# A change to a kernel

A Trainium2 kernel in raw Bass. Each change is traced through the code before it is run; then its result is given, and at the end why.

## The inputs

The reference program's inputs, by name, type and shape:

~~~text
x: float32 [4, 256, 256]
ctx_2048: float32 [4, 256, 256]
itok_BxS_13_99985: int32 [4, 256]
L0_attn_Wq: float32 [256, 256]
L0_attn_Wk: float32 [256, 256]
L0_attn_Wv: float32 [256, 256]
L0_attn_Wo: float32 [256, 256]
L0_xattn_gamma: float32 []
L0_ffn_w_up: float32 [512, 256]
L0_ffn_w_down: float32 [256, 512]
L1_attn_Wq: float32 [256, 32, 64]
L1_attn_bq: float32 [32, 64]
L1_attn_Wk: float32 [256, 8, 64]
L1_attn_bk: float32 [8, 64]
L1_attn_Wv: float32 [256, 8, 64]
L1_attn_bv: float32 [8, 64]
L1_attn_Wo: float32 [32, 64, 256]
L1_attn_bo: float32 [256]
L1_attn_sinks: float32 [32]
L1_ffn_gate_w: float32 [32, 256]
L1_ffn_Wg: float32 [32, 256, 96]
L1_ffn_Wu: float32 [32, 256, 96]
L1_ffn_Wd: float32 [32, 96, 256]
L1_ffn_cWg: float32 [16, 256, 128]
L1_ffn_cWu: float32 [16, 256, 128]
L1_ffn_cWd: float32 [16, 128, 256]
~~~

## The kernel

This version passes the check below. Parts that the changes do not touch are left out, as marked.

~~~python
import numpy as np
import concourse.bass as bass
from concourse import mybir
from contextlib import ExitStack
F32 = mybir.dt.float32
F32R = mybir.dt.float32r
BF16 = mybir.dt.bfloat16
U32 = mybir.dt.uint32
ALU = mybir.AluOpType
ACT = mybir.ActivationFunctionType
AX = mybir.AxisListType
B, S, D = 4, 256, 256
P = 128
NT = B * S // P
KD = D // P
H0, DK0 = 16, 16
HX, DX = 8, 32
I0 = 512
H1, HKV, D1 = 32, 8, 64
NQ1, NKV1 = H1 * D1, HKV * D1
NE, INTER = 32, 96
NC, CINTER = 16, 128
TOPK = 4
# ... lines 24 to 32 left out
MAGIC = 12582912.0
def need(eng, sem, value):
    if not (isinstance(value, int) and value <= 0):
        eng.wait_ge(sem, value)
# ... lines 37 to 41 left out
    def link(self, ins):
        self.n += 1
        ins.then_inc(self.sem, 1)
        self.eng.wait_ge(self.sem, self.n)
class Store:
    def __init__(self, nc, stack, passing=True):
        self.nc, self.stack, self.passing = nc, stack, passing
    def sb(self, name, shape, dt=F32):
        return self.stack.enter_context(self.nc.sbuf_tensor(name, shape, dt))
    def ps(self, name, shape, dt=F32):
        return self.stack.enter_context(self.nc.psum_tensor(name, shape, dt))
# ... lines 53 to 62 left out
class Norm:
    def __init__(self, nc, consts, st, name, R=None):
        self.nc = nc
        self.R = st.sb(name + "_R", [P, NT, D]) if R is None else R
        self.stats = st.sb(name + "_stats", [P, NT, 6])
        self.mv = st.sb(name + "_mv", [P, NT, 2])
        self.std = st.sb(name + "_std", [P, NT])
        self.rstd = st.sb(name + "_rstd", [P, NT])
        self.eps = consts["eps"]
        self.has_var = st.sem(name + "_has_var")
        self.has_std = st.sem(name + "_has_std")
        self.chain_sem = st.sem(name + "_dve")
        self.normed = st.sem(name + "_normed")
    def begin(self, dve):
        self.chain = Chain(dve, self.chain_sem)
    def stat(self, t, last=None):
        self.chain.link(self.nc.vector.bn_stats(self.stats[:, t, :], self.R[:, t, :]))
        done = self.nc.vector.bn_aggr(self.mv[:, t, :], self.stats[:, t, :])
        if t == NT - 1 if last is None else last:
            done.then_inc(self.has_var, 1)
    def stats_of(self, tiles):
        for t in tiles:
            done = self.nc.vector.bn_stats(self.stats[:, t, :], self.R[:, t, :])
        self.chain.link(done)
        for t in tiles:
            done = self.nc.vector.bn_aggr(self.mv[:, t, :], self.stats[:, t, :])
        done.then_inc(self.has_var, 1)
    def root(self, act):
        act.wait_ge(self.has_var, 1)
        self.nc.scalar.activation(self.std[:, :], self.mv[:, :, 1], ACT.Sqrt,
                                  bias=self.eps[:, 0:1]).then_inc(self.has_std, 1)
    def apply(self, dve, out):
        dve.wait_ge(self.has_std, 1)
        self.chain.link(self.nc.vector.reciprocal(self.rstd[:, :], self.std[:, :]))
        for t in range(NT):
            self.nc.vector.tensor_scalar(out[:, t, :], self.R[:, t, :], self.mv[:, t, 0:1],
                                         self.rstd[:, t:t + 1], ALU.subtract,
                                         ALU.mult).then_inc(self.normed, 1)
def staggered(stages, count=NT):
    for time in range(count + len(stages) - 1):
# ... lines 103 to 107 left out
        self.TU = st.sb("TU", [P, KD, I0], BF16)
        self.TD = st.sb("TD", [P, I0 // P, D], BF16)
        self.scale = st.sb("w_scale", [P, 2])
def project_0(nc, c, XT, W0, QT, KT, V, WU, WD, identb, ternary, loads, load_w0, load_rest):
    QK = 4 * P
    with ExitStack() as stack:
        st = Store(nc, stack)
        ps = st.ps("p0_ps", [P, 2, 512])
# ... lines 116 to 125 left out
        rot = st.sem("p0_rot")
# ... lines 127 to 139 left out
        def _(pe):
# ... lines 141 to 150 left out
            for t in range(NT):
                pe.wait_ge(loads["xT%d" % (t // 4)], 16)
# ... lines 153 to 161 left out
                    nc.tensor.matmul(psV[:, 1, D:D + 2], c["ones"], wabs[:, :], start=True,
                                     stop=True).then_inc(w_mean, 1)
# ... lines 164 to 173 left out
        def _(dve):
# ... lines 175 to 193 left out
            nc.vector.tensor_copy(identb[:], c["ident"])
            for t in range(NT):
                dve.wait_ge(made, t + 1)
                need(dve, roped, 2 * (t - 1))
                nc.vector.tensor_tensor(T1[:, t % 2, :].rearrange("p (r j) -> p r j", j=8),
                                        ps[:, t % 2, :].rearrange("p (r j) -> p r j", j=8),
                                        c["cos0"][:, t % 2, :].unsqueeze(1).to_broadcast([P, 64, 8]),
                                        ALU.mult).then_inc(rot, 1)
                out = T2[:, t % 2, :].rearrange("p (a e h j) -> p e a h j", a=2, e=2, h=H0)
                src = ps[:, t % 2, :].rearrange("p (a e h j) -> p e a h j", a=2, e=2, h=H0)
                for e in range(2):
                    nc.vector.tensor_tensor(
                        out[:, e], src[:, 1 - e],
                        c["sin0"][:, t % 2, e, :].unsqueeze(1).unsqueeze(1).to_broadcast([P, 2, H0, 8]),
                        ALU.mult).then_inc(rot, 1)
# ... lines 209 to 219 left out
        def _(pool):
# ... lines 221 to 223 left out
            for t in range(NT):
                pool.wait_ge(rot, 3 * (t + 1))
# ... lines 226 to 234 left out
        def _(act):
# ... lines 236 to 244 left out
            for t in range(NT):
                act.wait_ge(v_made, t + 1)
                out = V.rearrange("p (b g) k (h d) -> p b g k h d", g=4, h=4)[:, t // 2, :, t % 2, :, 0:DK0]
                nc.scalar.activation(out, psV[:, t % 2, 0:D].rearrange("p (g h d) -> p g h d", g=4, h=4),
                                     ACT.Copy).then_inc(v_kept, 1)
# ... lines 250 to 260 left out
        self.unit = []
# ... lines 262 to 275 left out
def layer_0(nc, c, X, QT, KT, V, AT, WO0, CTX, CT, GM, loads):
    plan = Layer0Plan()
    LT, slots = plan.LAG, plan.slots
    steps = slots + LT + 7
    with ExitStack() as stack:
        st = Store(nc, stack)
        R = st.sb("l0_R", [P, NT, D])
# ... lines 283 to 290 left out
        mv = st.sb("l0_mv", [P, 2, NT, 2])
        var = st.sb("l0_var", [P, 2, NT])
        rstd = st.sb("l0_rstd", [P, 2, NT])
# ... lines 294 to 303 left out
        def _(pe):
# ... lines 305 to 323 left out
            def turn(t):
                pe.wait_ge(s["normed"], t + 1)
# ... lines 326 to 332 left out
                            last = nc.tensor.transpose(psT[:, u, at:at + P], p, c["ident"])
                        else:
                            last = nc.tensor.matmul(psT[:, u, at:at + P], p, c["ident"], start=True, stop=True)
                    last.then_inc(s["turned"], 1)
            def mix(t):
                i, kt = t // 2, t % 2
                kind, b, g = plan.groups[i]
                if kt == 0:
                    pe.wait_ge(s["copied_a"], 2 * i + 2)
                    pe.wait_ge(s["copied_v"], 2 * i + 2)
                    need(pe, s["stored"], plan.unit[i] - 1)
                    if kind == "cross" and i == 0:
                        pe.wait_ge(loads["ctxT"], 16)
                for n in range(4):
                    rows = slice(n * 32, (n + 1) * 32)
                    if kind == "self":
                        v, at = V[:, 4 * b + g, kt, rows], kt * P
                        p = PT[:, i % 2, n, 0:S] if kt == 0 else PT[:, i % 2, n, S:S + P]
                    else:
                        v, at = CT[:, b, kt, g * P + n * 32:g * P + (n + 1) * 32], 0
                        p = PT[:, i % 2, n, kt * S:(kt + 1) * S]
                    last = nc.tensor.matmul(psO[rows, plan.unit[i] % 2, at:S], v, p,
                                            start=(kt == 0), stop=(kt == 1), skip_group_check=True)
                if kt == 1:
                    last.then_inc(s["mixed"], 1)
            def output(i):
                b, unit = plan.output_at[i]
                if b == 0:
                    pe.wait_ge(loads["wo0"], 16)
                pe.wait_ge(s["stored"], unit)
# ... lines 363 to 367 left out
                last.then_inc(s["mixed"], 1)
# ... lines 369 to 382 left out
        def _(dve):
            link = Chain(dve, s["chain"]).link
            def peak(t):
# ... lines 386 to 394 left out
                else:
                    for n in range(4):
                        nc.vector.tensor_tensor_reduce(
                            out=Sm[:, t % 2, n, :], in0=psS[:, 2 * (t % 2) + n // 2, n % 2, :],
                            in1=c["nothing"], scale=-INV_SQRT32, scalar=3.0e38, op0=ALU.add, op1=ALU.min,
                            accum_out=nm[:, t % 2, n:n + 1]).then_inc(s["maxed"], 1)
            def invert(t):
                dve.wait_ge(s["expd"], 4 * t + 4)
                need(dve, s["normed"], t - 1)
                nc.vector.reciprocal(rd[:, t % 2, :], den[:, t % 2, :]).then_inc(s["recip"], 1)
            def keep(t):
                dve.wait_ge(s["turned"], 2 * t + 2)
                i = t // 2
                if i >= 2:
                    dve.wait_ge(s["mixed"], plan.unit[i - 2] + 1)
                w = plan.width(t)
                nc.vector.tensor_copy(PT[:, i % 2, 2 * (t % 2) + 1, 0:w], psT[:, 1, 0:w]).then_inc(s["copied_v"], 1)
            def store(i):
                kind, b, g = plan.groups[i]
                unit = plan.unit[i]
                dve.wait_ge(s["mixed"], unit + 1)
                if kind == "self":
                    nc.vector.tensor_copy(AT[:, 4 * b + g, :], psO[:, unit % 2, 0:S]).then_inc(s["stored"], 1)
                else:
                    if b == 0 and g == 0:
                        dve.wait_ge(loads["gamma"], 16)
                    last = nc.vector.scalar_tensor_tensor(
                        out=R[:, 2 * b + g, :], in0=psO[:, unit % 2, 0:S], scalar=GM[:, 0:1], in1=X[:, 2 * b + g, :],
                        op0=ALU.mult, op1=ALU.add)
                    last.then_inc(s["stored"], 1)
                    if g == 1:
                        dve.wait_ge(s["stored"], unit + 1)
                        measure(1, b)
            def take(i):
                b, unit = plan.output_at[i]
                if b == 0:
                    dve.wait_ge(loads["x"], 16)
                dve.wait_ge(s["mixed"], unit + 1)
                nc.vector.tensor_tensor(R[:, 2 * b:2 * b + 2, :], psO[:, unit % 2, :].rearrange("p (t d) -> p t d", t=2),
                                        X[:, 2 * b:2 * b + 2, :], ALU.add).then_inc(s["stored"], 1)
                dve.wait_ge(s["stored"], unit + 1)
                measure(0, b)
            def measure(which, b):
                for t in (2 * b, 2 * b + 1):
                    last = nc.vector.bn_stats(stats[:, t, :], R[:, t, :])
                link(last)
                for t in (2 * b, 2 * b + 1):
                    last = nc.vector.bn_aggr(mv[:, which, t, :], stats[:, t, :])
                last.then_inc(s["has_var"], 1)
                roots.append((which, b))
            def apply(which, b):
                dve.wait_ge(s["has_rstd"], roots.index((which, b)) + 1)
                for t in (2 * b, 2 * b + 1):
                    nc.vector.tensor_scalar(X[:, t, :], R[:, t, :], mv[:, which, t, 0:1], rstd[:, which, t:t + 1],
                                            ALU.subtract, ALU.mult).then_inc(s["cross_x" if which else "self_x"], 1)
            due = {}
            for t in range(steps):
# ... lines 452 to 457 left out
                if t in due:
                    apply(*due[t])
# ... lines 460 to 468 left out
                if 0 <= m < slots and m % 2 == 0 and m // 2 in plan.output_at:
                    take(m // 2)
                    due[t + 2] = (0, plan.output_at[m // 2][0])
        @block.scalar
        def _(act):
            def exps(t):
                need(act, s["turned"], 2 * (t - 3))
                need(act, s["recip"], t - 1)
                for n in range(4):
                    act.wait_ge(s["maxed"], 4 * t + n + 1)
                    n_keys = plan.keys(t, n % 2)
                    nc.scalar.activation(Pr[:, t % 4, n, 0:n_keys], Sm[:, t % 2, n, 0:n_keys], ACT.Exp,
                                         bias=nm[:, t % 2, n:n + 1], scale=-1.0, accum_out=den[:, t % 2, n:n + 1]).then_inc(s["expd"], 1)
            def keep(t):
                act.wait_ge(s["turned"], 2 * t + 1)
                i = t // 2
                if i >= 2:
                    act.wait_ge(s["mixed"], plan.unit[i - 2] + 1)
                w = plan.width(t)
                nc.scalar.activation(PT[:, i % 2, 2 * (t % 2), 0:w], psT[:, 0, 0:w], ACT.Copy).then_inc(s["copied_a"], 1)
# ... lines 489 to 494 left out
        def _(pool):
            link = Chain(pool, s["rooted"]).link
            def norm(t):
                pool.wait_ge(s["recip"], t + 1)
                parts = ((0, P), (1, S)) if plan.kind(t) == "self" else ((None, S),)
                for qt, n_keys in parts:
# ... lines 501 to 503 left out
                        p, r, n = Pr[:, t % 4, qt::2, 0:n_keys], rd[:, t % 2, qt::2], 2
                    last = pool.tensor_tensor(p, p, r.unsqueeze(2).to_broadcast([P, n, n_keys]), ALU.mult)
                last.then_inc(s["normed"], 1)
            def root(n):
                which, b = roots[n]
                pool.wait_ge(s["has_var"], n + 1)
                tiles = slice(2 * b, 2 * b + 2)
                link(pool.tensor_tensor(var[:, which, tiles], mv[:, which, tiles, 1],
                                        c["eps"].to_broadcast([P, 2]), ALU.add))
                pool.tensor_tensor(rstd[:, which, tiles], var[:, which, tiles], c["power"].to_broadcast([P, 2]),
                                   ALU.pow).then_inc(s["has_rstd"], 1)
            at = {}
            for n, (which, b) in enumerate(roots):
                step = (2 * [i for i, o in plan.output_at.items() if o[0] == b][0] + LT + 3 if which == 0
                        else 2 * plan.groups.index(("cross", b, 1)) + LT + 4)
                at.setdefault(step, []).append(n)
            for t in range(steps):
                if t < slots:
                    norm(t)
                for n in at.get(t + 1, []):
                    root(n)
class Order:
    def __init__(self, st):
        self.index = st.sb("or_index", [P, NSORT, 2], U32)
        self.owner = st.sb("or_owner", [1, NOWN], mybir.dt.int32)
def feed_forward_0(nc, c, X, HAD, ternary, loads):
# ... lines 530 to 739 stand in the diff
    with ExitStack() as stack:
        st = Store(nc, stack)
        E = B
        T = one[:, 0:4096].rearrange("p (i a n) -> p i a n", i=2, a=4)
        EO = one[:, 4096:7168].rearrange("p (i e n) -> p i e n", i=3, e=2)
        XT = one[:, 7168:9216].rearrange("p (k n) -> p k n", k=KD)
        Sm = one[:, 0:2056].rearrange("p (i n k) -> p i n k", i=2, n=4)
        Pr = one[:, 2056:6168].rearrange("p (i n k) -> p i n k", i=4, n=4)
        PT = one[:, 6168:10264].rearrange("p (g n) -> p g n", g=2)
        nm = st.sb("a1_nm", [P, 2, 4])
        den = st.sb("a1_den", [P, 2, 4])
        rd = st.sb("a1_rd", [P, 2, 4])
        ln = Norm(nc, c, st, "o1", R=one[:, 0:NT * D].rearrange("p (t d) -> p t d", t=NT))
        warm = st.sb("a1_warm", [P, 2])
        tf = st.sb("or_tf", [P, NT])
        ge = st.sb("or_ge", [P, NT, E + 1])
        own = st.sb("or_own", [P, NT, E])
        sums = st.sb("or_sums", [P, 2, 2 * NT, E])
        ends = st.sb("or_ends", [P, 2, 2 * E])
        full = st.sb("or_full", [P, E])
        first = st.sb("or_first", [P, E])
        slot = st.sb("or_slot", [P, NT, E])
        pos = st.sb("or_pos", [P, NT])
        tile = st.sb("or_tile", [P, NT])
        place = st.sb("or_place", [P, NT])
        over = st.sb("or_over", [NOWN, E])
# ... lines 766 to 769 left out
        ps = st.ps("a1_ps", [P, 3, 2, 512])
        ends_ps = st.ps("a1_psO", [P, 2, 512])
        psX = ends_ps[:, 0, :].rearrange("p (k s) -> p k s", k=KD)
        psT = ps[:, 1].rearrange("p u (k s) -> p u k s", k=2)
        psR, psN, psP = ps[:, 1, 0, :], ps[:, 1, 1, :], ends_ps[:, 0, :]
        xT = st.sem("p1_xT")
# ... lines 776 to 788 left out
        normed = st.sem("a1_normed")
# ... lines 790 to 792 left out
        mixed = st.sem("a1_mixed")
# ... lines 794 to 797 left out
        jobs = [(n, g) for n in range(2) for g in range(PAIRS1)]
        LAST = len(jobs)
# ... lines 800 to 804 left out
        def landed(i):
            return 16 * sum(copies(g) for m, (n, g) in enumerate(jobs) if m <= i and m % 3 == i % 3)
# ... lines 807 to 814 left out
        def move(queue, e, moved):
            for i, (n, g) in enumerate(jobs):
# ... lines 817 to 826 left out
        def psS(t):
            return ps[:, 2 if t % 2 == 0 else 0].rearrange("p u (q k) -> p u q k", q=2)
        def psY(t):
            return ps[:, 2 if t % 4 < 2 else 0, t % 2, 0:D]
# ... lines 831 to 836 left out
        def keep_rows(queue, t):
            queue.wait_ge(ln.normed, t + 1)
            queue.dma_start(unsorted[t * P:(t + 1) * P], X[:, t, :]).then_inc(stored, 16)
        @block.sync
        def _(sp):
# ... lines 842 to 844 left out
            sp.wait_ge(mixed, GROUPS)
# ... lines 846 to 849 left out
        def _(pe):
            def turn_x(r):
                need(pe, xk, r)
                for k in range(KD):
                    for t in range(2):
                        last = nc.tensor.transpose(psX[:, k, t * P:(t + 1) * P],
                                                   X[:, 2 * r + t, k * P:(k + 1) * P], c["ident"][:, :])
                last.then_inc(xT, 1)
# ... lines 858 to 885 left out
            def turn(t):
                pe.wait_ge(normed, t + 1)
# ... lines 888 to 899 left out
            def mix(g, kt):
                if kt == 0:
                    pe.wait_ge(copied_a, 2 * g + 2)
                    pe.wait_ge(copied_v, 2 * g + 2)
                    need(pe, kept, g - 1)
                if g == 0:
                    pe.wait_ge(v_kept, NT)
                halves = PT[:, g % 2, :].rearrange("p (h k n) -> p h k n", h=2, k=2)
                for h in range(2):
                    last = nc.tensor.matmul(ends_ps[h * D1:(h + 1) * D1, g % 2, :], V[:, g, kt, :],
                                            halves[:, h, kt, :], start=(kt == 0), stop=(kt == 1))
                if kt == 1:
                    last.then_inc(mixed, 1)
# ... lines 913 to 931 left out
                nc.tensor.matmul(psR[:, 0:NT * E], c["before"], mine, start=True, stop=True)
                nc.tensor.matmul(psR[:, NT * E:2 * NT * E], c["ones"], mine, start=True,
                                 stop=True).then_inc(s["ranked"], 1)
# ... lines 935 to 937 left out
                nc.tensor.matmul(psN[0:1, 0:NOWN], owner[:, 0:1], c["ident"][0:NOWN, 0:NOWN],
                                 start=True, stop=True).then_inc(s["rowed"], 1)
# ... lines 940 to 989 left out
        def _(dve):
# ... lines 991 to 1017 left out
            def reverse(t):
                dve.wait_ge(expd, 4 * t + 4)
                need(dve, normed, t - 1)
                nc.vector.reciprocal(rd[:, t % 2, :], den[:, t % 2, :]).then_inc(recip, 1)
# ... lines 1022 to 1027 left out
            def store(g):
                dve.wait_ge(mixed, g + 1)
# ... lines 1030 to 1033 left out
            def own_experts():
# ... lines 1035 to 1042 left out
                nc.vector.tensor_tensor(own[:, :, :], ge[:, :, 0:E], ge[:, :, 1:E + 1],
                                        ALU.subtract).then_inc(s["own"], 1)
# ... lines 1045 to 1048 left out
            def take(t):
                dve.wait_ge(s["made"], t + 1)
                nc.vector.tensor_tensor(ln.R[:, t, :], psY(t), X[:, t, :], ALU.add).then_inc(s["taken"], 1)
                dve.wait_ge(s["taken"], t + 1)
                ln.stat(t)
            def positions():
# ... lines 1055 to 1059 left out
                a, step = 0, 1
                while step < NT:
                    link(nc.vector.tensor_tensor(sums[:, 1 - a, NT:, :], sums[:, a, NT:, :],
                                                 sums[:, a, NT - step:2 * NT - step, :], ALU.add))
                    a, step = 1 - a, 2 * step
# ... lines 1065 to 1069 left out
                b, step = 0, 1
                while step < E:
                    link(nc.vector.tensor_tensor(ends[:, 1 - b, E:], ends[:, b, E:],
                                                 ends[:, b, E - step:2 * E - step], ALU.add))
                    b, step = 1 - b, 2 * step
# ... lines 1075 to 1084 left out
                nc.vector.tensor_reduce(owner[:, 0:1], over[:, :], AX.X, ALU.add).then_inc(s["owned"], 1)
# ... lines 1086 to 1090 left out
                for out, width, of, done in ((in_tile, NSORT + 1, tile, "located"), (in_place, P, place, "placed")):
                    nc.vector.tensor_tensor(out[:, :, :],
                                            c["slots"][:, 0:width].unsqueeze(1).to_broadcast([P, NT, width]),
                                            of[:, :].unsqueeze(2).to_broadcast([P, NT, width]),
                                            ALU.is_equal).then_inc(s[done], 1)
# ... lines 1096 to 1141 left out
        def _(act):
            def exps(t):
# ... lines 1144 to 1150 left out
                for n in range(4):
                    act.wait_ge(maxed, 4 * t + n + 1)
                    nc.scalar.activation(Pr[:, t % 4, n, :], Sm[:, t % 2, n, :], ACT.Exp, bias=nm[:, t % 2, n:n + 1],
                                         scale=-1.0, accum_out=den[:, t % 2, n:n + 1]).then_inc(expd, 1)
            def keep(t):
# ... lines 1156 to 1160 left out
                nc.scalar.activation(turned_to(t // 2, 2 * (t % 2)), psT[:, 0, :, :],
                                     ACT.Copy).then_inc(copied_a, 1)
            for r in range(4):
                act.wait_ge(xT, r + 1)
                nc.scalar.activation(XT[:, :, 2 * r * P:(2 * r + 2) * P], psX[:, :, :], ACT.Copy).then_inc(xk, 1)
# ... lines 1166 to 1177 left out
        def _(pool):
# ... lines 1179 to 1183 left out
            def norm(t):
# ... lines 1185 to 1208 left out
def token_experts(nc, c, X, CT, GW, tiles, order, load_weights, loads, unsorted, stored, mixed, rows, in_rows):
    with ExitStack() as stack:
        st = Store(nc, stack)
        G = NT // 2
        xg = st.sb("te_xg", [P, NSORT, D])
        xt = st.sb("te_xt", [P, 2, KD, P])
# ... lines 1215 to 1219 left out
        R = st.sb("te_R", [P, NT, D + 2])
        std = st.sb("te_std", [P, NT])
        rstd = st.sb("te_rstd", [P, NT])
        zT = st.sb("te_zT", [P, 2, 2, KD, P])
        warm = st.sb("te_warm", [P, 2])
        psX = st.ps("te_psX", [P, 2, 512])
        psH = st.ps("te_psH", [P, 2, 512])
        psA = st.ps("te_psA", [P, 512])
        psY = st.ps("te_psY", [P, 2, 512])
# ... lines 1229 to 1256 left out
        def _(pe):
# ... lines 1258 to 1269 left out
            def x_turn(k):
                pe.wait_ge(gathered[k], 16)
                need(pe, s["xt"], k - 1)
                for kk in range(KD):
                    last = nc.tensor.transpose(psX[:, k % 2, kk * P:(kk + 1) * P],
                                               xg[:, k, kk * P:(kk + 1) * P], c["ident"][:, :])
                last.then_inc(s["xT"], 1)
            def up(k):
                pe.wait_ge(s["xt"], k + 1)
                need(pe, s["a"], k - 1)
                by_owner(psH[:, k % 2, 0:D], xt[:, k % 2], k).then_inc(s["h"], 1)
# ... lines 1281 to 1287 left out
            def down(k):
                pe.wait_ge(s["at"], k + 1)
                need(pe, s["taken"], k - 1)
                by_owner(psY[:, k % 2, 0:D], aT[:, k % 2], k).then_inc(s["down"], 1)
# ... lines 1292 to 1311 left out
        def _(act):
            def keep_xt(k):
                act.wait_ge(s["xT"], k + 1)
                need(act, s["h"], k - 1)
                nc.scalar.activation(xt[:, k % 2], psX[:, k % 2, 0:D].rearrange("p (k t) -> p k t", k=KD),
                                     ACT.Copy).then_inc(s["xt"], 1)
# ... lines 1318 to 1327 left out
            def root(g):
                act.wait_ge(back[g], 16)
                nc.scalar.activation(std[:, 2 * g:2 * g + 2], R[:, 2 * g:2 * g + 2, D + 1], ACT.Sqrt,
                                     bias=c["eps"][:, 0:1]).then_inc(s["std"], 1)
# ... lines 1332 to 1357 left out
        def _(dve):
# ... lines 1359 to 1363 left out
            def take(k):
                dve.wait_ge(s["down"], k + 1)
                nc.vector.tensor_tensor(y[:, k, 0:D], psY[:, k % 2, 0:D], xg[:, k, :],
                                        ALU.add).then_inc(s["taken"], 1)
                dve.wait_ge(s["taken"], k + 1)
                nc.vector.bn_stats(stats[:, k, :], y[:, k, 0:D]).then_inc(s["stat"], 1)
                dve.wait_ge(s["stat"], k + 1)
                nc.vector.bn_aggr(y[:, k, D:D + 2], stats[:, k, :]).then_inc(s["mixed"], 1)
# ... lines 1372 to 1381 left out
def route(nc, c, tiles):
    with ExitStack() as stack:
        st = Store(nc, stack)
        PAIRS = TOPK * NT
# ... lines 1386 to 1390 left out
        lg, sc, ex, sel = tiles.lg, tiles.sc, tiles.ex, tiles.sel
        picked = st.sb("ro_picked", [P, TOPK, NT, NE])
        chosen = st.sb("ro_chosen", [P, NT, NE], BF16)
        before = st.sb("ro_before", [P, P], BF16)
        ones = st.sb("ro_ones", [P, P], BF16)
        full = st.sb("ro_full", [P, NE])
# ... lines 1397 to 1408 left out
        psR = st.ps("ro_psR", [P, 512])
# ... lines 1410 to 1459 left out
        def _(dve):
# ... lines 1461 to 1484 left out
            a, step = 0, 1
            while step < NE:
                link(nc.vector.tensor_tensor(ends[:, 1 - a, pad:], ends[:, a, pad:],
                                             ends[:, a, pad - step:pad + NE - step], ALU.add))
                a, step = 1 - a, 2 * step
# ... lines 1490 to 1557 left out
    def take(self, spare):
        n = NT * NE
        self.lg, self.sc, self.ex = (spare[:, i * n:(i + 1) * n].rearrange("p (t e) -> p t e", t=NT) for i in range(3))
        self.sel = spare[:, 3 * n:(3 + TOPK) * n].rearrange("p (k t e) -> p k t e", k=TOPK, t=NT)
def experts(nc, c, X, CT, tiles, W, rows, in_rows, pairs, out, loads):
    with ExitStack() as stack:
        st = Store(nc, stack)
        xg = st.sb("ex_xg", [P, 4, D])
        xt = st.sb("ex_xt", [P, 2, KD, P])
# ... lines 1567 to 1577 left out
        ln = Norm(nc, c, st, "co", R=W.residual())
        shift = st.sb("co_shift", [P, NT])
        diag = W.diagonals()
        psX = st.ps("ex_psX", [P, 2, 512])
# ... lines 1582 to 1725 left out
                nc.tensor.matmul(summed[n], c["ident"], X[:, t, :], start=True, stop=False)
# ... lines 1727 to 1830 left out
            def stat(t, last=False):
                link(nc.vector.bn_stats(ln.stats[:, t, :], source[t]))
                done = nc.vector.bn_aggr(ln.mv[:, t, :], ln.stats[:, t, :])
                if last:
                    done.then_inc(ln.has_var, 1)
# ... lines 1836 to 1861 left out
def decoder(nc, x, xT, ctx, ctxT, tok, w0, wo0, gamma, wu, wd, had, w1, bqk, bv, wo1, bo1, sinks, gate,
            w_in, w_out, c_in, c_out, table, out):
    stack = ExitStack()
    with stack:
        Store.spent.clear()
        top = Store(nc, stack, passing=False)
        X = top.sb("X", [P, NT, D])
        TB = top.sb("table", [P, sum(TABLE.values())])
        identb = top.sb("identb", [P, P], BF16)
# ... lines 1871 to 1874 left out
        tiles = Tiles(top)
        loads = {n: top.sem("load_" + n) for n in (
            "x", "xT0", "xT1", "w0", "consts", "ctx", "ctxT", "tok", "gamma", "wo0", "wff", "had", "w1",
            "bias1", "wo1", "sinks", "bo1", "gate", "w_in", "c_in", "w_out", "c_out")}
# ... lines 1879 to 1882 left out
        mixed = nc.dram_tensor("mixed", (NT * P, D + 2), F32, kind="Internal").ap()
# ... lines 1884 to 1905 left out
            HAD = l0.sb("HAD", [P, KD, D])
# ... lines 1907 to 1943 left out
        W = Weights(room, spare[:, 0:NC * D])
# ... lines 1945 to 1998 left out
        ident=np.eye(P), ones=np.ones((P, P)),
# ... lines 2000 to 2007 left out
    had = np.array([[1.0]], f)
    while had.shape[0] < D:
        had = np.block([[had, had], [had, -had]])
# ... lines 2011 to 2021 left out
    table, had = constants()
# ... lines 2023 to 2037 left out
def kernel(**inputs):
# ... lines 2039 to 2042 left out
    for name, a in arrays_of(inputs).items():
        a = np.ascontiguousarray(a)
        arrays["in_" + name] = a
        args.append(nc.dram_tensor("in_" + name, a.shape, mybir.dt.from_np(a.dtype), kind="ExternalInput").ap())
# ... lines 2047 to 2050 left out
~~~

## The check

Each version is built for the chip and then run in the instruction-level simulator with its race detector on. The run must end, and the outputs must be finite and agree with the reference within bounds. A version can fail by a data race, a semaphore race, a deadlock, NaN or inf, wrong values, a read of memory that it has not written, or a refusal by the build. The simulator fills memory that was never written with NaN and refuses most reads of bytes that still belong to an earlier tile.

## Change 1, to the kernel above

~~~diff
--- before.py
+++ after.py
@@ -530,210 +530,288 @@
     with ExitStack() as stack:
         st = Store(nc, stack)
         TU, TD, wsc = ternary.TU, ternary.TD, ternary.scale
-        xt = st.sb("ff_xt", [P, KD, P])
-        q1 = st.sb("ff_q1", [P, D])
-        q1b = st.sb("ff_q1b", [P, D], BF16)
-        q1T = st.sb("ff_q1T", [P, KD, P], BF16)
-        hr = st.sb("ff_hr", [P, I0])
-        h = st.sb("ff_h", [P, I0])
-        hT = st.sb("ff_hT", [P, 4, P])
-        z = st.sb("ff_z", [P, 2, 4, P])
-        half = st.sb("ff_half", [P, 4, P])
-        full = st.sb("ff_full", [P, 2, 4, P])
-        q2 = st.sb("ff_q2", [P, I0])
-        q2b = st.sb("ff_q2b", [P, I0], BF16)
-        q2T = st.sb("ff_q2T", [P, 4, P], BF16)
+        PAIRS, MIXES = NT // 2, ((0, 1), (2, 3), (4, 5), (6,), (7,))
+        xt = st.sb("ff_xt", [P, PAIRS, 2, KD, P])
+        q1 = st.sb("ff_q1", [P, PAIRS, 2, D])
+        q1b = st.sb("ff_q1b", [P, PAIRS, 2, D], BF16)
+        q1T = st.sb("ff_q1T", [P, PAIRS, 2, KD, P], BF16)
+        hr = st.sb("ff_hr", [P, 2, I0])
+        h = st.sb("ff_h", [P, 2, I0])
+        hT = st.sb("ff_hT", [P, 2, 4, P])
+        z = st.sb("ff_z", [P, NT, 4, P])
+        half = st.sb("ff_half", [P, 2, 4, P])
+        full = st.sb("ff_full", [P, NT, 4, P])
+        q2 = st.sb("ff_q2", [P, NT, I0])
+        q2b = st.sb("ff_q2b", [P, NT, I0], BF16)
+        q2T = st.sb("ff_q2T", [P, 2, 4, P], BF16)
         am = st.sb("ff_am", [P, 2, NT])
-        m1 = st.sb("ff_m1", [P, 2, NT])
+        m = st.sb("ff_m", [P, 2, NT])
         rc = st.sb("ff_rc", [P, 2, NT])
         sc = st.sb("ff_sc", [P, 2, NT])
         dq = st.sb("ff_dq", [P, 2, NT])
-        psX = st.ps("ff_psX", [P, 512])
-        psR = st.ps("ff_psR", [P, 512])
+        unit = st.sb("ff_unit", [P, NT])
+        warm = st.sb("ff_warm", [P, 1])
+        psXH = st.ps("ff_psXH", [P, 2, 512])
+        psR = st.ps("ff_psR", [P, 4, 512])
         psQ = st.ps("ff_psQ", [P, 1024], BF16)
         psU = st.ps("ff_psU", [P, 512])
-        psH = st.ps("ff_psH", [P, 4, P])
-        psR2 = st.ps("ff_psR2", [P, 512])
-        psQ2 = st.ps("ff_psQ2", [P, 1024], BF16)
-        psY = st.ps("ff_psY", [P, 512])
+        psQ2 = psR[:, 2, :].bitcast(BF16)
+        psY = psR[:, 3, 0:D]
         ln = Norm(nc, c, st, "ff")
         s = {n: st.sem("ff_" + n) for n in (
             "xT", "xt", "rot", "q1", "q1b", "q1T", "q1Tc", "up", "hr", "h",
             "hT", "hTc", "rot2", "rot2c", "mixed", "pool", "q2", "q2b", "q2T", "q2Tc", "down", "taken")}
         ident, identb = c["ident"], c["identb"]
-        def in_slots(steps):
-            for n in range(NT + 8):
-                for step, lag in steps:
-                    if 0 <= n - lag < NT:
-                        step(n - lag)
         rd0 = 1.0 / 16.0
         rd1 = c["rsqrt512"]
         block = stack.enter_context(nc.Block())
         @block.tensor
         def _(pe):
-            pe.wait_ge(loads["had"], 16)
-            def x_turn(t):
-                need(pe, s["xt"], t)
-                for k in range(KD):
-                    last = nc.tensor.transpose(psX[:, k * P:(k + 1) * P],
-                                               X[:, t, k * P:(k + 1) * P], ident[:, :])
+            def x_turn(p):
+                need(pe, s["xt"], p - 1)
+                for i in range(2):
+                    for k in range(KD):
+                        last = nc.tensor.transpose(psXH[:, p % 2, (2 * i + k) * P:(2 * i + k + 1) * P],
+                                                   X[:, 2 * p + i, k * P:(k + 1) * P], ident[:, :])
                 last.then_inc(s["xT"], 1)
-            def rotate(t):
-                pe.wait_ge(s["xt"], t + 1)
-                need(pe, s["q1"], t)
-                for k in range(KD):
-                    last = nc.tensor.matmul(psR[:, 0:D], xt[:, k, :], HAD[:, k, 0:D],
-                                            start=(k == 0), stop=(k == KD - 1))
+            def rotate(p):
+                pe.wait_ge(s["xt"], p + 1)
+                if p == 0:
+                    pe.wait_ge(loads["had"], 16)
+                for i in range(2):
+                    for k in range(KD):
+                        last = nc.tensor.matmul(psR[:, p, i * D:(i + 1) * D], xt[:, p, i, k, :], HAD[:, k, 0:D],
+                                                start=(k == 0), stop=(k == KD - 1))
                 last.then_inc(s["rot"], 1)
-            def q_turn(t):
-                pe.wait_ge(s["q1b"], t + 1)
-                need(pe, s["q1Tc"], t)
-                for k in range(KD):
-                    last = nc.tensor.transpose(psQ[:, k * P:(k + 1) * P],
-                                               q1b[:, k * P:(k + 1) * P], identb[:, :])
+            def q_turn(p):
+                pe.wait_ge(s["q1b"], p + 1)
+                need(pe, s["q1Tc"], p)
+                for i in range(2):
+                    for k in range(KD):
+                        last = nc.tensor.transpose(psQ[:, (2 * i + k) * P:(2 * i + k + 1) * P],
+                                                   q1b[:, p, i, k * P:(k + 1) * P], identb[:, :])
                 last.then_inc(s["q1T"], 1)
             def up(t):
-                pe.wait_ge(s["q1Tc"], t + 1)
+                pe.wait_ge(s["q1Tc"], t // 2 + 1)
                 need(pe, s["hr"], t)
                 for k in range(KD):
-                    last = nc.tensor.matmul(psU[:, :], q1T[:, k, :], TU[:, k, :],
+                    last = nc.tensor.matmul(psU[:, :], q1T[:, t // 2, t % 2, k, :], TU[:, k, :],
                                             start=(k == 0), stop=(k == KD - 1))
                 last.then_inc(s["up"], 1)
             def h_turn(t):
                 pe.wait_ge(s["h"], t + 1)
-                need(pe, s["hTc"], t)
+                if t < 2:
+                    pe.wait_ge(s["xt"], PAIRS)
+                need(pe, s["hTc"], t - 1)
                 for k in range(4):
-                    last = nc.tensor.transpose(psH[:, k, :], h[:, k * P:(k + 1) * P], ident[:, :])
+                    last = nc.tensor.transpose(psXH[:, t % 2, k * P:(k + 1) * P], h[:, t % 2, k * P:(k + 1) * P],
+                                               ident[:, :])
                 last.then_inc(s["hT"], 1)
             def rotate2(t):
                 pe.wait_ge(s["hTc"], t + 1)
-                need(pe, s["rot2c"], t)
+                if t < 2:
+                    pe.wait_ge(s["q1"], t + 1)
+                need(pe, s["rot2c"], t - 1)
                 for k in range(4):
-                    last = nc.tensor.matmul(psR2[:, k * P:(k + 1) * P], hT[:, k, :], HAD[:, 0, 0:P],
+                    last = nc.tensor.matmul(psR[:, t % 2, k * P:(k + 1) * P], hT[:, t % 2, k, :], HAD[:, 0, 0:P],
                                             start=True, stop=True)
                 last.then_inc(s["rot2"], 1)
             def q2_turn(t):
                 pe.wait_ge(s["q2b"], t + 1)
+                if t == 0:
+                    pe.wait_ge(s["q1"], 3)
                 need(pe, s["q2Tc"], t)
                 for k in range(4):
-                    last = nc.tensor.transpose(psQ2[:, k * P:(k + 1) * P],
-                                               q2b[:, k * P:(k + 1) * P], identb[:, :])
+                    last = nc.tensor.transpose(psQ2[:, k * P:(k + 1) * P], q2b[:, t, k * P:(k + 1) * P],
+                                               identb[:, :])
                 last.then_inc(s["q2T"], 1)
             def down(t):
                 pe.wait_ge(s["q2Tc"], t + 1)
+                if t == 0:
+                    pe.wait_ge(s["q1"], 4)
                 need(pe, s["taken"], t)
                 for k in range(4):
-                    last = nc.tensor.matmul(psY[:, 0:D], q2T[:, k, :], TD[:, k, :],
+                    last = nc.tensor.matmul(psY, q2T[:, t % 2, k, :], TD[:, k, :],
                                             start=(k == 0), stop=(k == 3))
                 last.then_inc(s["down"], 1)
-            in_slots([(rotate, 1), (x_turn, 0), (rotate2, 5), (h_turn, 4), (up, 3), (q_turn, 2), (down, 8),
-                      (q2_turn, 7)])
+            x_turn(0)
+            x_turn(1)
+            rotate(0)
+            x_turn(2)
+            rotate(1)
+            x_turn(3)
+            rotate(2)
+            rotate(3)
+            for n in range(NT + 2):
+                if n < NT:
+                    if n % 2 == 0:
+                        q_turn(n // 2)
+                    up(n)
+                if 0 <= n - 1 < NT:
+                    h_turn(n - 1)
+                if 0 <= n - 2:
+                    rotate2(n - 2)
+            q2_turn(0)
+            for t in range(NT):
+                if t + 1 < NT:
+                    q2_turn(t + 1)
+                down(t)
         @block.scalar
         def _(act):
-            def keep_xt(t):
-                act.wait_ge(s["xT"], t + 1)
-                need(act, s["rot"], t)
-                nc.scalar.activation(xt[:, :, :], psX[:, 0:D].rearrange("p (k t) -> p k t", k=KD),
+            def keep_xt(p):
+                act.wait_ge(s["xT"], p + 1)
+                nc.scalar.activation(xt[:, p].rearrange("p i k t -> p (i k t)"), psXH[:, p % 2, :],
                                      ACT.Copy).then_inc(s["xt"], 1)
-            def round1(t):
-                act.wait_ge(s["q1"], t + 1)
-                need(act, s["q1T"], t)
-                nc.scalar.activation(q1b[:, :], q1[:, :], ACT.Copy, bias=-MAGIC).then_inc(s["q1b"], 1)
-            def keep_q1(t):
-                act.wait_ge(s["q1T"], t + 1)
-                need(act, s["up"], t)
-                nc.scalar.activation(q1T[:, :, :], psQ[:, 0:D].rearrange("p (k t) -> p k t", k=KD),
+            def round1(p):
+                act.wait_ge(s["q1"], p + 1)
+                nc.scalar.activation(q1b[:, p], q1[:, p], ACT.Copy, bias=-MAGIC).then_inc(s["q1b"], 1)
+            def keep_q1(p):
+                act.wait_ge(s["q1T"], p + 1)
+                nc.scalar.activation(q1T[:, p].rearrange("p i k t -> p (i k t)"), psQ[:, 0:4 * P],
                                      ACT.Copy).then_inc(s["q1Tc"], 1)
-            def relu(t):
-                act.wait_ge(s["up"], t + 1)
-                nc.scalar.activation(hr[:, :], psU[:, :], ACT.Relu,
-                                     scale=dq[:, 0, t:t + 1]).then_inc(s["hr"], 1)
+            def square(t):
                 act.wait_ge(s["hr"], t + 1)
-                need(act, s["hT"], t)
-                nc.scalar.activation(h[:, :], hr[:, :], ACT.Square).then_inc(s["h"], 1)
+                need(act, s["hT"], t - 1)
+                nc.scalar.activation(h[:, t % 2, :], hr[:, t % 2, :], ACT.Square).then_inc(s["h"], 1)
             def keep_h(t):
                 act.wait_ge(s["hT"], t + 1)
-                need(act, s["rot2"], t)
-                nc.scalar.activation(hT[:, :, :], psH[:, :, :], ACT.Copy).then_inc(s["hTc"], 1)
+                need(act, s["rot2"], t - 1)
+                nc.scalar.activation(hT[:, t % 2].rearrange("p k t -> p (k t)"), psXH[:, t % 2, :],
+                                     ACT.Copy).then_inc(s["hTc"], 1)
             def keep_rot2(t):
                 act.wait_ge(s["rot2"], t + 1)
-                need(act, s["mixed"], t - 1)
-                nc.scalar.activation(z[:, t % 2], psR2.rearrange("p (b n) -> p b n", b=4),
+                nc.scalar.activation(z[:, t].rearrange("p k t -> p (k t)"), psR[:, t % 2, :],
                                      ACT.Copy).then_inc(s["rot2c"], 1)
             def round2(t):
                 act.wait_ge(s["q2"], t + 1)
-                need(act, s["q2T"], t)
-                nc.scalar.activation(q2b[:, :], q2[:, :], ACT.Copy, bias=-MAGIC).then_inc(s["q2b"], 1)
+                nc.scalar.activation(q2b[:, t], q2[:, t], ACT.Copy, bias=-MAGIC).then_inc(s["q2b"], 1)
             def keep_q2(t):
                 act.wait_ge(s["q2T"], t + 1)
-                need(act, s["down"], t)
-                nc.scalar.activation(q2T[:, :, :], psQ2[:, 0:I0].rearrange("p (k t) -> p k t", k=4),
+                need(act, s["down"], t - 1)
+                nc.scalar.activation(q2T[:, t % 2].rearrange("p k t -> p (k t)"), psQ2[:, 0:I0],
                                      ACT.Copy).then_inc(s["q2Tc"], 1)
-            in_slots([(keep_xt, 0), (keep_rot2, 5), (keep_h, 4), (relu, 3), (keep_q1, 2), (keep_q2, 7),
-                      (round1, 1), (round2, 6)])
-            ln.root(act)
+            def root(n, tiles):
+                act.wait_ge(ln.has_var, n + 1)
+                nc.scalar.activation(ln.std[:, tiles], ln.mv[:, tiles, 1], ACT.Sqrt,
+                                     bias=c["eps"][:, 0:1]).then_inc(ln.has_std, 1)
+            nc.scalar.activation(warm[:, 0:1], c["ones"][:, 0:1], ACT.Sqrt)
+            for p in range(PAIRS):
+                keep_xt(p)
+            round1(0)
+            keep_q1(0)
+            square(0)
+            round1(1)
+            square(1)
+            keep_h(0)
+            keep_q1(1)
+            for n in range(1, NT):
+                if n + 1 < NT:
+                    if n in (1, 3):
+                        round1((n + 3) // 2)
+                    square(n + 1)
+                keep_h(n)
+                keep_rot2(n - 1)
+                if n in (3, 5):
+                    keep_q1((n + 1) // 2)
+            keep_rot2(NT - 1)
+            round2(0)
+            round2(1)
+            for t in range(NT):
+                keep_q2(t)
+                if t + 2 < NT:
+                    round2(t + 2)
+                if t == 6:
+                    root(0, slice(0, 6))
+            root(1, slice(6, 8))
         @block.gpsimd
         def _(pool):
             link = Chain(pool, s["pool"]).link
-            def mix(t):
-                pool.wait_ge(s["rot2c"], t + 1)
-                need(pool, s["mixed"], t)
-                r = t % 2
-                pool.tensor_tensor(half[:, 0::2, :], z[:, r, 0::2, :], z[:, r, 1::2, :], ALU.add)
-                link(pool.tensor_tensor(half[:, 1::2, :], z[:, r, 0::2, :], z[:, r, 1::2, :], ALU.subtract))
-                need(pool, s["q2"], t - 1)
-                pool.tensor_tensor(full[:, r, 0:2, :], half[:, 0:2, :], half[:, 2:4, :], ALU.add)
-                pool.tensor_tensor(full[:, r, 2:4, :], half[:, 0:2, :], half[:, 2:4, :],
-                                   ALU.subtract).then_inc(s["mixed"], 1)
-            for t in range(NT):
-                mix(t)
+            for tiles in MIXES:
+                on, n = slice(tiles[0], tiles[-1] + 1), len(tiles)
+                pool.wait_ge(s["rot2c"], tiles[-1] + 1)
+                pool.tensor_tensor(half[:, 0:n, 0::2, :], z[:, on, 0::2, :], z[:, on, 1::2, :], ALU.add)
+                link(pool.tensor_tensor(half[:, 0:n, 1::2, :], z[:, on, 0::2, :], z[:, on, 1::2, :], ALU.subtract))
+                pool.tensor_tensor(full[:, on, 0:2, :], half[:, 0:n, 0:2, :], half[:, 0:n, 2:4, :], ALU.add)
+                link(pool.tensor_tensor(full[:, on, 2:4, :], half[:, 0:n, 0:2, :], half[:, 0:n, 2:4, :],
+                                        ALU.subtract))
+                pool.sem_inc(s["mixed"], 1)
         @block.vector
         def _(dve):
             ln.begin(dve)
             link = ln.chain.link
-            def quantise(jobs):
-                def each(make):
-                    for job in jobs:
-                        last = make(*job)
-                    return last
-                link(each(lambda i, t, src, out, norm, done: nc.vector.tensor_reduce(
-                    am[:, i, t:t + 1], src, AX.X, ALU.max, apply_absolute_value=True)))
-                link(each(lambda i, t, src, out, norm, done: nc.vector.tensor_scalar(
-                    m1[:, i, t:t + 1], am[:, i, t:t + 1], norm, 1e-5, ALU.mult, ALU.max)))
-                link(each(lambda i, t, src, out, norm, done: nc.vector.reciprocal(
-                    rc[:, i, t:t + 1], m1[:, i, t:t + 1])))
-                each(lambda i, t, src, out, norm, done: nc.vector.tensor_scalar(
-                    dq[:, i, t:t + 1], m1[:, i, t:t + 1], wsc[:, i:i + 1], 1.0 / 127.0, ALU.mult, ALU.mult))
-                link(each(lambda i, t, src, out, norm, done: nc.vector.tensor_scalar(
-                    sc[:, i, t:t + 1], rc[:, i, t:t + 1], 127.0, norm, ALU.mult, ALU.mult)))
-                link(each(lambda i, t, src, out, norm, done: nc.vector.tensor_scalar(
-                    out, src, sc[:, i, t:t + 1], 127.0, ALU.mult, ALU.min)))
-                each(lambda i, t, src, out, norm, done: nc.vector.tensor_scalar(
-                    out, out, -127.0, MAGIC, ALU.max, ALU.add).then_inc(s[done], 1))
-            def quantise_both(time):
-                jobs = []
-                if 0 <= time - 6 < NT:
-                    dve.wait_ge(s["mixed"], time - 5)
-                    need(dve, s["q2b"], time - 6)
-                    jobs.append((1, time - 6, full[:, (time - 6) % 2].rearrange("p b n -> p (b n)"), q2[:, :], rd1, "q2"))
-                if 0 <= time - 1 < NT:
-                    dve.wait_ge(s["rot"], time)
-                    need(dve, s["q1b"], time - 1)
-                    jobs.append((0, time - 1, psR[:, 0:D], q1[:, :], rd0, "q1"))
-                if jobs:
-                    quantise(jobs)
+            def quantise1(p):
+                on = slice(2 * p, 2 * p + 2)
+                dve.wait_ge(s["rot"], p + 1)
+                link(nc.vector.tensor_reduce(am[:, 0, on], psR[:, p, :].rearrange("p (i d) -> p i d", i=2), AX.X,
+                                             ALU.max, apply_absolute_value=True))
+                link(nc.vector.tensor_scalar(m[:, 0, on], am[:, 0, on], rd0, 1e-5, ALU.mult, ALU.max))
+                link(nc.vector.reciprocal(rc[:, 0, on], m[:, 0, on]))
+                link(nc.vector.tensor_scalar(sc[:, 0, on], rc[:, 0, on], 127.0, rd0, ALU.mult, ALU.mult))
+                for i in range(2):
+                    last = nc.vector.tensor_scalar(q1[:, p, i, :], psR[:, p, i * D:(i + 1) * D],
+                                                   sc[:, 0, 2 * p + i:2 * p + i + 1], MAGIC, ALU.mult, ALU.add)
+                last.then_inc(s["q1"], 1)
+                link(nc.vector.tensor_scalar(dq[:, 0, on], m[:, 0, on], wsc[:, 0:1], 1.0 / 127.0, ALU.mult, ALU.mult))
+                link(nc.vector.scalar_tensor_tensor(out=unit[:, on], in0=dq[:, 0, on], scalar=rd1, in1=dq[:, 0, on],
+                                                    op0=ALU.mult, op1=ALU.mult))
+            def relu(t):
+                dve.wait_ge(s["up"], t + 1)
+                need(dve, s["h"], t - 1)
+                nc.vector.tensor_scalar(hr[:, t % 2, :], psU[:, :], 0.0, None, ALU.max).then_inc(s["hr"], 1)
+            def quantise2(n):
+                tiles = MIXES[n]
+                on = slice(tiles[0], tiles[-1] + 1)
+                dve.wait_ge(s["mixed"], n + 1)
+                link(nc.vector.tensor_reduce(am[:, 1, on], full[:, on].rearrange("p i k t -> p i (k t)"), AX.X,
+                                             ALU.max, apply_absolute_value=True))
+                link(nc.vector.tensor_tensor(m[:, 1, on], am[:, 1, on], unit[:, on], ALU.mult))
+                link(nc.vector.tensor_scalar(m[:, 1, on], m[:, 1, on], 1e-5, None, ALU.max))
+                link(nc.vector.reciprocal(rc[:, 1, on], m[:, 1, on]))
+                link(nc.vector.scalar_tensor_tensor(out=sc[:, 1, on], in0=rc[:, 1, on], scalar=127.0, in1=unit[:, on],
+                                                    op0=ALU.mult, op1=ALU.mult))
+                for t in tiles:
+                    nc.vector.tensor_scalar(q2[:, t, :], full[:, t].rearrange("p k t -> p (k t)"),
+                                            sc[:, 1, t:t + 1], MAGIC, ALU.mult, ALU.add).then_inc(s["q2"], 1)
+                link(nc.vector.tensor_scalar(dq[:, 1, on], m[:, 1, on], wsc[:, 1:2], 1.0 / 127.0, ALU.mult, ALU.mult))
             def take(t):
                 dve.wait_ge(s["down"], t + 1)
-                nc.vector.scalar_tensor_tensor(out=ln.R[:, t, :], in0=psY[:, 0:D],
-                                               scalar=dq[:, 1, t:t + 1], in1=X[:, t, :],
+                nc.vector.scalar_tensor_tensor(out=ln.R[:, t, :], in0=psY, scalar=dq[:, 1, t:t + 1], in1=X[:, t, :],
                                                op0=ALU.mult, op1=ALU.add).then_inc(s["taken"], 1)
                 dve.wait_ge(s["taken"], t + 1)
-                ln.stat(t)
-            for time in range(NT + 8):
-                quantise_both(time)
-                if time >= 8:
-                    take(time - 8)
-            ln.apply(dve, X)
+                ln.stat(t, last=t in (5, 7))
+            def apply(n, tiles):
+                dve.wait_ge(ln.has_std, n + 1)
+                link(nc.vector.reciprocal(ln.rstd[:, tiles], ln.std[:, tiles]))
+                for t in range(tiles.start, tiles.stop):
+                    nc.vector.tensor_scalar(X[:, t, :], ln.R[:, t, :], ln.mv[:, t, 0:1], ln.rstd[:, t:t + 1],
+                                            ALU.subtract, ALU.mult).then_inc(ln.normed, 1)
+            quantise1(0)
+            quantise1(1)
+            relu(0)
+            relu(1)
+            quantise1(2)
+            relu(2)
+            relu(3)
+            quantise1(3)
+            relu(4)
+            relu(5)
+            quantise2(0)
+            relu(6)
+            relu(7)
+            quantise2(1)
+            take(0)
+            take(1)
+            quantise2(2)
+            take(2)
+            take(3)
+            quantise2(3)
+            take(4)
+            take(5)
+            quantise2(4)
+            take(6)
+            apply(0, slice(0, 6))
+            take(7)
+            apply(1, slice(6, 8))
 def attention_1(nc, c, X, one, in_place, W1, BQK, BV, NSK, WO1, wo1, BO1, TOK, QT, KT, V, order, unsorted, stored, W_in, w_in, loads):
     PAIRS1 = HKV // 4 + HKV
     SLOTS, LT, GROUPS = 2 * HKV * B, 2, HKV * B
~~~

### Trace

1. Diff, in order.
 - Tiles: `xt`, `q1`, `q1b`, `q1T` get four pairs. `hr`, `h`, `hT`, `half`, `q2T` get two slots. `z`, `full`, `q2`, `q2b` get eight tiles. `unit` and `warm` are new, and `m1` becomes `m`.
 - PSUM: `psXH` 2 banks, `psR` 4, `psQ` 1, `psU` 1; `psQ2` and `psY` become views of `psR` banks 2 and 3.
 - PE: `x_turn`, `rotate`, `q_turn` go by pair, the rest by tile; `in_slots` gives way to a hand-written order.
 - ACT: ReLU leaves, `square` stays; `root` is split; hand-written order.
 - Pool: five `MIXES`, with `mixed` raised by `sem_inc`.
 - DVE: `quantise1`, `relu`, `quantise2`, `take`, `apply` in a hand-written order.

2. PSUM space. 2 + 4 + 1 + 1 = 8 banks of 2 KiB, exactly the eight there are. `psR[:, 2, :].bitcast(BF16)` is 1024 bf16 elements, and `q2_turn` writes 512 of them. The sum closes. SBUF grows by many KiB (`z`, `full`, `q2` at 16 KiB each), but the room around these tiles depends on left-out lines, so no total can be formed.

3. Do new users of shared banks wait for the old ones? `x_turn(2)` writes bank 0 of `psXH` after `need(pe, s["xt"], 1)`, so `keep_xt(0)` has read it. `h_turn(0)` and `h_turn(1)` wait for `xt` >= 4, and `h_turn(2)` needs `hTc` >= 1. `rotate2(0)` waits for `q1` >= 1 and `rotate2(1)` for `q1` >= 2, so DVE has left `psR` banks 0 and 1. `rotate2(2)` needs `rot2c` >= 1. `q2_turn(0)` waits for `q1` >= 3 and `down(0)` for `q1` >= 4. Later, `q2_turn(t)` needs `q2Tc` >= t and `down(t)` needs `taken` >= t. Each reader is covered.

4. Accumulation in `rotate(p)`: two groups share bank p, and group i=0 has run both its k before group i=1 starts. The Trainium skill's PSUM page says a first matmul clears the written bits of the bank, not its data. The finished group keeps its values.

5. SBUF slots. `hr[:, t % 2]` is rewritten by `relu(t)` after `need(dve, s["h"], t - 1)`; for t=2 this is `h` >= 1, so `square(0)` has read it. `h` is rewritten by `square(2)` after `hT` >= 1, `hT` by `keep_h(2)` after `rot2` >= 1, and `q2T` by `keep_q2(2)` after `down` >= 1. The pair buffers are written once per pair, so dropping `need(act, s["rot"], t)` and its like is covered.

6. DVE operands. In `quantise1(0)` the chain am, m, rc, sc is linked at each step before `q1` reads `sc`. `dq` is linked before `unit` reads it. `unit[:, on]` for `quantise2(0)` (tiles 0, 1) comes from pair 0. Each new name has a writer before its reader. `relu` reads one PSUM tensor and writes fp32 SBUF, which VectorE may do.

7. The hand-written orders must now mesh, since each queue stalls at its first unmet wait. ACT after the four `keep_xt`: `round1(0)`, `keep_q1(0)`, `square(0)`, `round1(1)`, `square(1)`, `keep_h(0)`, `keep_q1(1)`. PE: n=0 `q_turn(0)`, `up(0)`; n=1 `up(1)`, `h_turn(0)`; n=2 `q_turn(1)`, `up(2)`, `h_turn(1)`, `rotate2(0)`. DVE: `quantise1(0)`, `quantise1(1)`, `relu(0)`, `relu(1)`. `square(0)` waits for `hr` >= 1, from `up(0)`, from `q1Tc` >= 1: met by `keep_q1(0)`. `square(1)` needs `up(1)`, also pair 0. `keep_q1(1)` needs `q_turn(1)`, which needs `q1b` >= 2: met by `round1(1)`. All of these advance, leaving `q1Tc` = 2.

8. ACT loop, n=1: `round1(2)`, with `q1` >= 3 from `quantise1(2)`; then `square(2)`, with `hr` >= 3 from `up(2)`, which waits for `q1Tc` >= 2: met. `keep_h(1)` and `keep_rot2(0)` follow from PE n=2. n=2: `square(3)` needs `up(3)`, again pair 1: met. `keep_h(2)` and `keep_rot2(1)` are served by PE n=3.

9. n=3: does `keep_q1(2)` come early enough for tile 4? The body is `if n in (1, 3): round1((n + 3) // 2)`, then `square(n + 1)`, then `keep_h(n)`, `keep_rot2(n - 1)`, and only then `if n in (3, 5): keep_q1((n + 1) // 2)`.
 - `round1(3)` needs `q1` >= 4; DVE reaches `quantise1(3)` after `relu(3)`, so it passes.
 - `square(4)` waits for `hr` >= 5. Only `relu` raises `hr`, and `relu(4)` waits for `up` >= 5.
 - The fifth `up` increment is from `up(4)`, in PE n=4 after `q_turn(2)`. `up(4)` executes `pe.wait_ge(s["q1Tc"], t // 2 + 1)`, that is 3.
 - `q1Tc` stands at 2. Its third increment is `keep_q1(2)`, at the end of ACT's n=3 body, behind `square(4)`.

10. Could anything else break the ring? `q_turn(2)` itself runs, since `q1b` is at least 3 and `q1Tc` is 2, so `q1T` reaches 3, but its only consumer is `keep_q1(2)`. No other line raises `q1Tc`, `up` or `hr`. ACT waits on `hr`, DVE on `up`, PE on `q1Tc`, and each increment sits behind the next engine's wait. Pool has done `MIXES[0]` (`rot2c` 2) and waits for `rot2c` >= 4, so it gives no help. The ring does not depend on timing.

11. Remaining places. On Pool, the `sem_inc` on `mixed` follows `link`, whose `wait_ge` holds until the last `full` write completes. In the tail, `root(0)` comes after `keep_q2(6)` and needs `take(5)`, while `keep_q2(7)` needs only `down(5)` through `need(act, s["down"], 6)`; `take(6)` then follows before `apply(0)`. That part would mesh, but it is never reached.

12. Weighing. Bank reuse and slot reuse close by their waits. The SBUF total is unknown and could at most lead to a refusal. The ring of step 9 (`square(4)` → `relu(4)` → `up(4)` → `keep_q1(2)` → behind `square(4)`) is certain on every schedule. The forecast is a deadlock in the feed-forward block, before any output is written.

Verdict before the run: it deadlocks (chance of passing: 3 in 100).

### Result

The version deadlocked.

~~~text
DeadlockException: Deadlock detected!
simulate(): machine quiescent with 9 timeline(s) still parked — deadlock:
  Core 0: DVE waits for PE, PE waits for ACT, ACT waits for DVE.
  Core 0: DVE is stuck at I-3390 (EventSemaphore, just before kernel.py:760): ff_up (Sem163) is 4 and must be >= 5. PE I-2965 (Matmult, kernel.py:598) would add 1, but comes 2 instructions after I-2963, where PE is stuck; 3 more instructions would add to it.
  Core 0: PE is stuck at I-2963 (EventSemaphore, just before kernel.py:598): ff_q1Tc (Sem162) is 2 and must be >= 3. ACT I-3199 (Activation, kernel.py:670) would add 1, but comes 5 instructions after I-3191, where ACT is stuck; 1 more instruction would add to it.
  Core 0: ACT is stuck at I-3191 (EventSemaphore, just before kernel.py:675): ff_hr (Sem164) is 4 and must be >= 5. DVE I-3391 (TensorScalarPtr, kernel.py:760) would add 1, but comes 1 instruction after I-3390, where DVE is stuck; 3 more instructions would add to it.
  Core 0: SP is stuck at I-3547 (EventSemaphore): barrier_Pool_Activation_PE_DVE_SP_release (Sem97) is 0 and must be >= 1. PL I-3550 (EventSemaphore, just before kernel.py:60) would add 4, but comes 23 instructions after I-3286, where PL is stuck; 6 more instructions would add to it.
  Core 0: PL is stuck at I-3286 (TensorTensor, kernel.py:732): ff_rot2c (Sem169) is 2 a
~~~

## Trying a fix

Step 9 found this fault. ACT's `ff_hr` at 4 of 5 is `square(4)`, DVE's `ff_up` at 4 of 5 is `relu(4)`, and PE's `ff_q1Tc` at 2 of 3 is `up(4)`. The same slip puts `keep_q1(3)` behind `square(6)`; both must move earlier.

~~~diff
--- before.py
+++ after.py
@@ -712,6 +712,6 @@
                 keep_h(n)
                 keep_rot2(n - 1)
-                if n in (3, 5):
-                    keep_q1((n + 1) // 2)
+                if n in (2, 4):
+                    keep_q1(n // 2 + 1)
             keep_rot2(NT - 1)
             round2(0)
~~~

`keep_q1(2)` now precedes `square(4)` and `keep_q1(3)` precedes `square(6)`. Their turns need `round1(2)` and `round1(3)`, issued at n=1 and n=3. PE reaches `q_turn(2)` after `rotate2(1)` and `q_turn(3)` after `rotate2(3)`, both served by earlier ACT copies. The tail also meshes when traced. No space or semaphore total changes. What remains is a numeric or race fault that the deadlock hid. Chance of passing: 88 in 100.

The patched version passed the check.

The run confirms that the ring is gone and that no fault behind it shows in this check; the patched version was not run on a chip. The patch cures the order: every wait and both copies stay.

## Why change 1 failed

Each engine runs its stream in order and stops at an unmet wait; the code and the message carry this rule. Before the change, `in_slots` gave ACT `(relu, 3)` and `(keep_q1, 2)`, so `keep_q1(t)` was issued one slot before `relu(t)`. A chip would hang too (not run): the Trainium skill's "Debugging Trainium Hangs" names unsatisfiable semaphore waits as a cause of hangs.

The trace in hindsight. Step 9 decided it, and step 10 closed it by ruling out another source for the increments. Step 11 is false where it says "`keep_q2(7)` needs only `down(5)`": it also executes `act.wait_ge(s["q2T"], t + 1)`, value 8, and follows `root(0)` on ACT. This does not touch the finding. The SBUF total left open in step 2, which rested on left-out lines, is settled for the checker: the program was built and simulated. The patched version keeps the order of the tail that step 11 read, so that part meshes there. No second fault was named.

To carry over. When per-tile steps on one engine become a hand-written mix of pair and tile steps, check at each first tile of a pair (here 4 and 6) that the copy feeding it is issued before any wait on that same engine for a result made from it.
